# A change to a kernel

A Trainium2 kernel in Tile for eight cores. Each change is traced through the code before it is run; then its result is given, and at the end why.

## The inputs

From the reference program:

~~~python
kernel_name = 'mk_cond_resid_d4_seqx_r2_4bebe5'
~~~

The reference program's inputs, by name, type and shape, before any split over the cores:

~~~text
x: bfloat16 [32, 128, 2048]
cond_128: bfloat16 [32, 128]
fside_S_0: bfloat16 [128]
L0_cond_W0: bfloat16 [128, 128]
L0_cond_b0: bfloat16 [128]
L0_cond_W1: bfloat16 [128, 128]
L0_cond_b1: bfloat16 [128]
L0_cond_W2: bfloat16 [128, 8]
L0_cond_b2: bfloat16 [8]
L0_cond_weight: bfloat16 [8, 128, 128, 1]
L0_cond_bias_k: bfloat16 [8, 128]
L1_cond_weight: bfloat16 [128, 32, 9]
L1_cond_c_weight: bfloat16 [128, 128]
L2_cond_W0: bfloat16 [128, 128]
L2_cond_b0: bfloat16 [128]
L2_cond_W1: bfloat16 [128, 128]
L2_cond_b1: bfloat16 [128]
L2_cond_W2: bfloat16 [128, 8]
L2_cond_b2: bfloat16 [8]
L2_cond_weight: bfloat16 [8, 128, 128, 1]
L2_cond_bias_k: bfloat16 [8, 128]
L3_cond_W0: bfloat16 [128, 128]
L3_cond_b0: bfloat16 [128]
L3_cond_W1: bfloat16 [128, 128]
L3_cond_b1: bfloat16 [128]
L3_cond_W2: bfloat16 [128, 8]
L3_cond_b2: bfloat16 [8]
L3_cond_weight: bfloat16 [8, 128, 128, 1]
L3_cond_bias_k: bfloat16 [8, 128]
~~~

## The kernel

This version passes the check below.

~~~python
from concourse import mybir, bass
from concourse.libnrt import PhysicalAddress, get_dma_mask_from_physical, logical_to_physical_core_id
from concourse.masks import make_identity
BF = mybir.dt.bfloat16
F32 = mybir.dt.float32
ACT = mybir.ActivationFunctionType
ALU = mybir.AluOpType
AX = mybir.AxisListType
ET = mybir.EngineType
NB = 4
H = 2048
X0 = 272
X1 = 1040
CH = [(0, 256), (256, 256), (512, 512), (1024, 512), (1536, 512)]
ROUNDS = [(0, 0, 256), (0, 256, 256), (0, 512, 512), (0, 1024, 512), (0, 1536, 512),
          (1, 0, 512), (1, 512, 512), (1, 1024, 1024),
          (2, 0, 1024), (2, 1024, 1024), (3, 0, 1024), (3, 1024, 1024)]
ENGINES_TO_RANK0 = 3 * 16 + 4 * 8
NETS = {0: "L0", 2: "L2", 3: "L3"}
def input_shard_spec():
    return {
        "x": (("core_a", "core_b", "hbm"), None, None),
        "cond_128": (("core_a", "core_b", "hbm"), None),
    }
def kernel(tc, ins, outs):
    nc = tc.nc
    x, out = ins["x"], outs[0]
    V, S, T, G = nc.vector, nc.scalar, nc.tensor, nc.gpsimd
    with (
        tc.sbuf_pool(name="sbuf", bufs=1) as P,
        tc.sbuf_pool(name="work", bufs=3) as W,
        tc.psum_pool(name="ps", bufs=8) as PS,
        nc.allow_non_contiguous_dma(reason="a transposed 4 x 128 load and columns"),
        tc.manual_schedule(engines={ET.PE, ET.Activation, ET.DVE, ET.Pool, ET.SP}),
    ):
        recv = [P.tile([128, 7, n], BF, name=f"recv{i}") for i, (_, _, n) in enumerate(ROUNDS)]
        mine = [P.tile([128, H], BF, name=f"mine{b}") for b in range(NB)]
        def bank(name, dtype=F32):
            return PS.tile([128, 512 if dtype == F32 else 1024], dtype, name=name, tag="p")
        zero = P.tile([128, 512], BF, name="zero")
        V.memset(zero[:], 0.0)
        ident = P.tile([128, 128], BF, name="ident")
        dummy = P.tile([128, 1], BF, name="dummy")
        S.activation(dummy[:], zero[:, 0:1], ACT.Gelu)
        onesK = P.tile([128, 128], BF, name="onesK")
        V.memset(onesK[:], 1.0 / 256)
        xt = P.tile([128, NB, H + 2], BF, name="xt")
        V.memset(xt[:, :, 0:1], 0.0)
        V.memset(xt[:, :, H + 1 : H + 2], 0.0)
        Z = P.tile([128, NB, 2, H + 8], BF, name="Z")
        V.memset(Z[:, :, :, 0:4], 0.0)
        V.memset(Z[:, :, :, H + 3 : H + 8], 0.0)
        wd = P.tile([128, 10, 2, 32], BF, name="wd")
        V.memset(wd[:, 9, :, :], 0.0)
        E2 = P.tile([128, NB, 136], BF, name="E2")
        V.memset(E2[:], 0.0)
        bk = {g: P.tile([128, 128], BF, name=f"bk_{g}") for g in NETS}
        for g in NETS:
            V.memset(bk[g][:], 0.0)
        mask16 = P.tile([128, 16], BF, name="mask16")
        mask64 = P.tile([128, 128], BF, name="mask64")
        V.memset(mask64[:, 64:128], 0.0)
        gm = P.tile([128, 2], F32, name="gm")
        def load(eng, name, shape, src):
            t = P.tile(shape, BF, name=name)
            eng.dma_start(out=t[:], in_=src)
            return t
        col = lambda k: ins[k][:].unsqueeze(1)
        wview = lambda n: ins[f"{n}_cond_weight"][:, :, :, :].rearrange("k (h l) i one -> (k h) (l i one)", l=8)
        w0, w1, w2, b0, b1, b2, wt = ({} for _ in range(7))
        def lw0(e, g): w0[g] = load(e, f"w0_{g}", [128, 128], ins[f"{NETS[g]}_cond_W0"][:, :])
        def lw1(e, g): w1[g] = load(e, f"w1_{g}", [128, 128], ins[f"{NETS[g]}_cond_W1"][:, :])
        def lw2(e, g): w2[g] = load(e, f"w2_{g}", [128, 8], ins[f"{NETS[g]}_cond_W2"][:, :])
        def lb0(e, g): b0[g] = load(e, f"b0_{g}", [128, 1], col(f"{NETS[g]}_cond_b0"))
        def lb1(e, g): b1[g] = load(e, f"b1_{g}", [128, 1], col(f"{NETS[g]}_cond_b1"))
        def lb2(e, g): b2[g] = load(e, f"b2_{g}", [128, 8], ins[f"{NETS[g]}_cond_b2"][:].unsqueeze(0).broadcast_to([128, 8]))
        def lwt(e, g): wt[g] = load(e, f"wt_{g}", [128, 1024], wview(NETS[g]))
        def lbk(e, g): e.dma_start(out=bk[g][:].rearrange("(k h) c -> k h c", h=16)[:, 0, :], in_=ins[f"{NETS[g]}_cond_bias_k"][:, :])
        Y = nc.sync
        condT = load(Y, "condT", [128, NB], ins["cond_128"][:, :].rearrange("b d -> d b"))
        lw0(Y, 0)
        lw1(Y, 0)
        lw2(Y, 0)
        lb2(Y, 0)
        lw0(Y, 2)
        lw0(Y, 3)
        lwt(Y, 0)
        lw1(Y, 2)
        lw1(Y, 3)
        wn = load(Y, "wn", [128, 288], ins["L1_cond_weight"][:, :, :].rearrange("o i t -> o (i t)"))
        lw2(Y, 2)
        lw2(Y, 3)
        Y.dma_start(out=xt[:, 0, 1 : 1 + X0], in_=x[0][:, 0:X0])
        lwt(Y, 3)
        lwt(Y, 2)
        Y.dma_start(out=xt[:, 0, 1 + X0 : 1 + X1], in_=x[0][:, X0:X1])
        lbk(Y, 2)
        lbk(Y, 3)
        Y.dma_start(out=xt[:, 0, 1 + X1 : 1 + H], in_=x[0][:, X1:H])
        Y.dma_start(out=xt[:, 1, 1 : 1 + H], in_=x[1])
        Y.dma_start(out=xt[:, 2:4, 1 : 1 + H], in_=x[2:4, :, :].rearrange("b c h -> c b h"))
        lb0(G, 0)
        lb1(G, 0)
        G.affine_select(out=ident[:], in_=zero[:, 0:128], compare_op=ALU.not_equal, fill=1.0, base=0, pattern=[[-1, 128]],
                        channel_multiplier=1)
        lb0(G, 2)
        lb0(G, 3)
        lb1(G, 2)
        lb1(G, 3)
        lb2(G, 2)
        lb2(G, 3)
        lbk(G, 0)
        cwn = load(G, "cwn", [128, 128], ins["L1_cond_c_weight"][:, :])
        fs = load(G, "fs", [128, 1], col("fside_S_0"))
        maskk = P.tile([128, 8], F32, name="maskk")
        with nc.allow_low_precision(reason="sums of one 1 and zeros"):
            V.tensor_reduce(out=maskk[:], in_=ident[:].rearrange("p (k j) -> p k j", j=16), axis=AX.X, op=ALU.add)
            V.tensor_reduce(out=mask16[:], in_=ident[:].rearrange("p (k j) -> p j k", j=16), axis=AX.X, op=ALU.add)
            V.tensor_reduce(out=mask64[:, 0:64], in_=ident[:].rearrange("p (k j) -> p j k", j=64), axis=AX.X, op=ALU.add)
        V.tensor_reduce(out=gm[:], in_=maskk[:].rearrange("p (a g j) -> p g a j", g=2, j=2), axis=AX.XY, op=ALU.add)
        w2h = {g: P.tile([128, 8], BF, name=f"w2h{g}") for g in NETS}
        def prep_w(g):
            V.tensor_scalar(out=w2h[g][:], in0=w2[g][:], scalar1=0.5, scalar2=None, op0=ALU.mult)
        def fill(k, n=128):
            for _ in range(k):
                T.matmul(junk[:, 0:n], lhsT=zero[:, 0:128], rhs=zero[:, 0:n], start=True, stop=True)
        def mm_h(ps, ws, g, rhs):
            T.matmul(ps, lhsT=ws[g][:], rhs=rhs, start=True, stop=True)
        def mm_lg(lg, g, h2, bs):
            n = len(bs)
            for i, b in enumerate(bs):
                T.matmul(lg[:, i, :], lhsT=h2[:, b : b + 1].broadcast_to([128, 128]), rhs=w2h[g][:], start=i == 0, stop=False)
            T.matmul(lg, lhsT=onesK[:], rhs=b2[g][:].unsqueeze(1).broadcast_to([128, n, 8]), start=False, stop=True)
        def soft_max(lg, n, tag):
            mx = P.tile([128, n], F32, name=f"mx{tag}")
            V.reduce_max(out=mx[:], in_=lg, axis=AX.X)
            return mx
        def soft_tanh(lg, mx, n, tag):
            th = P.tile([128, n, 8], F32, name=f"th{tag}")
            if n <= 2:
                for i in range(n):
                    S.activation(th[:, i, :], lg[:, i, :], ACT.Tanh, scale=-1.0, bias=mx[:, i : i + 1])
            else:
                V.tensor_tensor(out=th[:], in0=lg, in1=mx[:].unsqueeze(2).broadcast_to([128, n, 8]), op=ALU.subtract)
                S.activation(th[:], th[:], ACT.Tanh, scale=-1.0)
            return th
        def soft_r(th, n, tag):
            rr = P.tile([128, n, 8], F32, name=f"rr{tag}")
            V.tensor_scalar(out=rr[:], in0=th[:], scalar1=1.0, scalar2=None, op0=ALU.add)
            V.reciprocal(out=rr[:], in_=rr[:])
            return rr
        def soft_own(rr, n, tag):
            own = P.tile([128, n], F32, name=f"own{tag}")
            tmp = P.tile([128, n, 8], F32, name=f"tmp{tag}")
            if n <= 2:
                for i in range(n):
                    V.scalar_tensor_tensor(out=tmp[:, i, :], in0=rr[:, i, :], scalar=-0.5, in1=maskk[:], op0=ALU.add, op1=ALU.mult,
                                           accum_out=own[:, i : i + 1])
            else:
                V.scalar_tensor_tensor(out=tmp[:], in0=rr[:], scalar=-0.5, in1=maskk[:].unsqueeze(1).broadcast_to([128, n, 8]),
                                       op0=ALU.add, op1=ALU.mult)
                V.reduce_sum(out=own[:], in_=tmp[:], axis=AX.X)
            return own
        def soft_sum(rr, n, tag):
            rs = P.tile([128, n], F32, name=f"rs{tag}")
            V.reduce_sum(out=rs[:], in_=rr[:], axis=AX.X)
            V.tensor_scalar(out=rs[:], in0=rs[:], scalar1=-4.0, scalar2=None, op0=ALU.add)
            V.reciprocal(out=rs[:], in_=rs[:])
            return rs
        def spread(dst, own, n):
            if n == 1:
                V.tensor_scalar(out=dst[:, 0, :], in0=mask16[:], scalar1=own, scalar2=None, op0=ALU.mult)
            else:
                V.tensor_tensor(out=dst, in0=own.unsqueeze(2).broadcast_to([128, n, 16]),
                                in1=mask16[:].unsqueeze(1).broadcast_to([128, n, 16]), op=ALU.mult)
        view8 = lambda t, n: t[:, 0 : 8 * n].rearrange("p (b k) -> p b k", k=8)
        E2v = E2[:, :, 7:135].rearrange("p b (j e) -> p b j e", e=8)[:, :, :, 0]
        L0 = P.tile([128, NB, 16], BF, name="L0")
        L3 = P.tile([128, NB, 16], BF, name="L3")
        BT = P.tile([128, NB, 128], BF, name="BT")
        c0 = P.tile([128, 2, NB], F32, name="c0")
        cw = P.tile([128, 5, 128], BF, name="cw")
        cwc = P.tile([128, 128], BF, name="cwc")
        cb = P.tile([128, NB], F32, name="cb")
        A2 = P.tile([128, NB, 128], BF, name="A2")
        A3T = P.tile([128, NB, 128], BF, name="A3T")
        MT = P.tile([128, NB, 128], BF, name="MT")
        a2 = P.tile([128, NB], BF, name="a2")
        a3 = P.tile([128, NB], F32, name="a3")
        d = P.tile([128, NB], F32, name="d")
        h1 = {g: P.tile([128, NB], BF, name=f"h1_{g}") for g in NETS}
        h2 = {g: P.tile([128, NB], BF, name=f"h2_{g}") for g in NETS}
        def agg_t(dst, g, rhs):
            for l in range(8):
                T.matmul(dst[..., l], lhsT=wt[g][:, 128 * l : 128 * l + 128], rhs=rhs, start=True, stop=True)
        def agg_n(dst, b):
            for l in range(8):
                T.matmul(dst, lhsT=E2[:, b, 7 - l : 135 - l], rhs=wt[2][:, 128 * l : 128 * l + 128], start=(l == 0), stop=(l == 7))
        def plus_i(dst, src, r):
            V.scalar_tensor_tensor(out=dst, in0=src, scalar=r, in1=ident[:], op0=ALU.mult, op1=ALU.add)
        STEPS = [(b, j) for b in range(NB) for j in range(len(CH))]
        zps, yps, y1s, ops = {}, {}, {}, {}
        def span(i):
            b, j = STEPS[i]
            h0, n = CH[j]
            lo = 3 if j == 0 else h0 + 8
            hi = H + 4 if j == len(CH) - 1 else h0 + n + 8
            return b, j, h0, n, lo, hi
        def s1(i):
            if i >= len(STEPS):
                return
            b, j, h0, n, lo, hi = span(i)
            zp = zps[i] = [bank("zp0"), bank("zp1")]
            for q in range(2):
                for s in range(2):
                    T.matmul(zp[q][64 * s : 64 * s + 64, 0 : hi - lo], lhsT=BT[:, b, 64 * q : 64 * q + 64],
                             rhs=xt[:, b, lo - 3 + s : hi - 3 + s], start=True, stop=True)
        def addb(eng, dst, src, bias):
            if eng is S:
                S.activation(dst, src, ACT.Identity, bias=bias)
            else:
                V.tensor_scalar(out=dst, in0=src, scalar1=bias, scalar2=None, op0=ALU.add)
        def zev(i, engs):
            if i >= len(STEPS):
                return
            b, j, h0, n, lo, hi = span(i)
            zp = zps[i]
            for q in range(2):
                addb(engs[q], Z[:, b, q, lo:hi], zp[q][:, 0 : hi - lo], c0[:, q, b : b + 1])
            if j == 0:
                if b == 0:
                    G.memset(Z[0:64, b, :, 3:4], 0.0)
                else:
                    S.activation(Z[0:64, b, :, 3:4], zero[0:64, 0:2].unsqueeze(2), ACT.Copy)
            if j == len(CH) - 1:
                S.activation(Z[64:128, b, :, H + 3 : H + 4], zero[64:128, 0:2].unsqueeze(2), ACT.Copy)
        def conv(i):
            b, j, h0, n, lo, hi = span(i)
            yp = yps[i] = bank("yp")
            for p in range(5):
                for q in range(2):
                    T.matmul(yp[64 * q : 64 * q + 64, 0:n], lhsT=cw[:, p, 64 * q : 64 * q + 64],
                             rhs=Z[:, b, q, h0 + 2 * p : h0 + 2 * p + n], start=(p == 0), stop=(p == 4))
        def halves(engs, n):
            return [(engs[0], 0, n)] if len(engs) == 1 else [(engs[0], 0, n // 2), (engs[1], n // 2, n)]
        def y1ev(i, engs):
            b, j, h0, n, lo, hi = span(i)
            y1 = y1s[i] = W.tile([128, 512], BF, name="y1")
            for e, u, v in halves(engs, n):
                addb(e, y1[:, u:v], yps[i][:, u:v], cb[:, b : b + 1])
        def s3(i):
            if i < 0:
                return
            b, j, h0, n, lo, hi = span(i)
            op = ops[i] = bank("op")
            for q in range(2):
                T.matmul(op[64 * q : 64 * q + 64, 0:n], lhsT=MT[:, b, 64 * q : 64 * q + 64], rhs=y1s[i][:, 0:n], start=True, stop=True)
        def oev(i, engs):
            if i < 0:
                return
            b, j, h0, n, lo, hi = span(i)
            for e, u, v in halves(engs, n):
                addb(e, mine[b][:, h0 + u : h0 + v], ops[i][:, u:v], d[:, b : b + 1])
        ALL = [0, 1, 2, 3]
        junk = bank("junk")
        fill(5, 512)
        sa = bank("sa")
        mm_h(sa[:, 0:4], w0, 0, condT[:])
        S.activation(h1[0][:], sa[:, 0:4], ACT.Gelu, bias=b0[0][:])
        fill(3)
        mm_h(sa[:, 4:8], w1, 0, h1[0][:])
        S.activation(h2[0][:], sa[:, 4:8], ACT.Gelu, bias=b1[0][:])
        prep_w(0)
        fill(3)
        la = bank("la")
        lg0 = view8(la, 4)
        mm_lg(lg0, 0, h2[0], ALL)
        mx0 = soft_max(lg0, NB, "0")
        th0 = soft_tanh(lg0, mx0, NB, "0")
        fill(9)
        rr0 = soft_r(th0, NB, "0")
        own0 = soft_own(rr0, NB, "0")
        spread(L0[:], own0[:], NB)
        rs0 = soft_sum(rr0, NB, "0")
        sb, sc = bank("sb"), bank("sc")
        for g, t in ((2, sb), (3, sc)):
            mm_h(t[:, 0:4], w0, g, condT[:])
            S.activation(h1[g][:], t[:, 0:4], ACT.Gelu, bias=b0[g][:])
        for g, t in ((2, sb), (3, sc)):
            mm_h(t[:, 4:8], w1, g, h1[g][:])
            S.activation(h2[g][:], t[:, 4:8], ACT.Gelu, bias=b1[g][:])
        ap0 = bank("ap0")
        agg_t(ap0[:].rearrange("p (b h l) -> p b h l", b=NB, l=8), 0, L0[:])
        def make_bt(b):
            plus_i(BT[:, b, :], ap0[:, 128 * b : 128 * b + 128], rs0[:, b : b + 1])
        prep_w(2)
        prep_w(3)
        make_bt(0)
        fill(12)
        wn3 = wn[:].rearrange("o (i t) -> o t i", t=9)
        S.activation(wd[:, 0:9, 0, :], wn3, ACT.Copy, scale=gm[:, 0:1])
        S.activation(wd[:, 0:9, 1, :], wn3, ACT.Copy, scale=gm[:, 1:2])
        lb0_, lbr = bank("lb0"), bank("lbr")
        lgb, lgbr = view8(lb0_, 2), view8(lbr, 6)
        mm_lg(lgb[:, 0:1, :], 2, h2[2], [0])
        mm_lg(lgb[:, 1:2, :], 3, h2[3], [0])
        mxb = soft_max(lgb, 2, "b")
        thb = soft_tanh(lgb, mxb, 2, "b")
        cpb = sa[:, 16:24].rearrange("p (q b) -> p q b", q=2)
        for q in range(2):
            for s in range(2):
                T.matmul(cpb[64 * s : 64 * s + 64, q, :], lhsT=bk[0][:, 64 * q : 64 * q + 64], rhs=L0[:, :, 0], start=True, stop=True)
        V.tensor_tensor(out=c0[:], in0=cpb, in1=rs0[:].unsqueeze(1).broadcast_to([128, 2, NB]), op=ALU.mult)
        tps = [bank("tpa"), bank("tpb")]
        for p in range(5):
            t = tps[p // 3][:, 128 * (p % 3) : 128 * (p % 3) + 128]
            T.matmul(t, lhsT=wd[:, 2 * p : 2 * p + 2, :, :].rearrange("o s g i -> o (s g i)"), rhs=ident[:], start=True, stop=p != 2)
            if p == 2:
                T.matmul(t, lhsT=mask64[:], rhs=ident[:], start=False, stop=True)
        rrb = soft_r(thb, 2, "b")
        S.activation(cw[:, 0:3, :], tps[0][:, 0:384].rearrange("p (t o) -> p t o", o=128), ACT.Copy)
        S.activation(cw[:, 3:5, :], tps[1][:, 0:256].rearrange("p (t o) -> p t o", o=128), ACT.Copy)
        s1(0)
        tq = bank("tq", BF)
        T.transpose(tq[:, 0:128], cwn[:], ident[:])
        fill(4)
        ownb = soft_own(rrb, 2, "b")
        spread(L3[:, 0:1, :], ownb[:, 1:2], 1)
        spread(E2v[:, 0:1, :], ownb[:, 0:1], 1)
        zev(0, (S, S))
        V.tensor_copy(out=cwc[:], in_=tq[:, 0:128])
        rsb = soft_sum(rrb, 2, "b")
        pa, pb, pc = bank("pa"), bank("pb"), bank("pc")
        agg_t(pb[:, 0:128].rearrange("p (h l) -> p h l", l=8), 3, L3[:, 0, :])
        plus_i(A3T[:, 0, :], pb[:, 0:128], rsb[:, 1:2])
        agg_n(pa[:, 0:128], 0)
        plus_i(A2[:, 0, :], pa[:, 0:128], rsb[:, 0:1])
        T.matmul(sa[:, 24:28], lhsT=cwc[:], rhs=condT[:], start=True, stop=True)
        S.activation(cb[:], sa[:, 24:28], ACT.Identity, bias=fs[:])
        conv(0)
        T.matmul(pc[:, 0:1], lhsT=bk[2][:], rhs=E2[:, 0:1, 7], start=True, stop=True)
        T.matmul(pc[:, 1:2], lhsT=bk[3][:], rhs=L3[:, 0:1, 0], start=True, stop=True)
        T.matmul(pa[:, 128:256], lhsT=A2[:, 0, :], rhs=A3T[:, 0, :], start=True, stop=True)
        y1ev(0, (V,))
        S.activation(MT[:, 0, :], pa[:, 128:256], ACT.Copy)
        V.tensor_tensor(out=a2[:, 0:1], in0=pc[:, 0:1], in1=rsb[:, 0:1], op=ALU.mult)
        V.tensor_tensor(out=a3[:, 0:1], in0=pc[:, 1:2], in1=rsb[:, 1:2], op=ALU.mult)
        s1(1)
        zev(1, (S, S))
        T.matmul(pc[:, 8:9], lhsT=A3T[:, 0, :], rhs=a2[:, 0:1], start=True, stop=True)
        V.tensor_tensor(out=d[:, 0:1], in0=pc[:, 8:9], in1=a3[:, 0:1], op=ALU.add)
        s3(0)
        oev(0, (V,))
        def rest():
            mx = soft_max(lgbr, 6, "br")
            yield
            th = soft_tanh(lgbr, mx, 6, "br")
            yield
            rr = P.tile([128, 6, 8], F32, name="rrbr")
            V.tensor_scalar(out=rr[:], in0=th[:], scalar1=1.0, scalar2=None, op0=ALU.add)
            yield
            V.reciprocal(out=rr[:], in_=rr[:])
            yield
            r = P.tile([128, 6], F32, name="rsbr")
            V.reduce_sum(out=r[:], in_=rr[:], axis=AX.X)
            own = soft_own(rr, 6, "br")
            yield
            V.tensor_scalar(out=r[:], in0=r[:], scalar1=-4.0, scalar2=None, op0=ALU.add)
            spread(E2v[:, 1:4, :], own[:, 0:3], 3)
            spread(L3[:, 1:4, :], own[:, 3:6], 3)
            V.reciprocal(out=r[:], in_=r[:])
            yield
            p3 = bank("a3r")
            agg_t(p3[:, 0:384].rearrange("p (b h l) -> p b h l", b=3, l=8), 3, L3[:, 1:4, :])
            T.matmul(p3[:, 384:387], lhsT=bk[2][:], rhs=E2[:, 1:4, 7], start=True, stop=True)
            T.matmul(p3[:, 392:395], lhsT=bk[3][:], rhs=L3[:, 1:4, 0], start=True, stop=True)
            yield
            V.tensor_tensor(out=a2[:, 1:4], in0=p3[:, 384:387], in1=r[:, 0:3], op=ALU.mult)
            V.tensor_tensor(out=a3[:, 1:4], in0=p3[:, 392:395], in1=r[:, 3:6], op=ALU.mult)
            plus_i(A3T[:, 1, :], p3[:, 0:128], r[:, 3:4])
            yield
            plus_i(A3T[:, 2, :], p3[:, 128:256], r[:, 4:5])
            plus_i(A3T[:, 3, :], p3[:, 256:384], r[:, 5:6])
            yield
            p2 = bank("a2r")
            for b in range(1, NB):
                agg_n(p2[:, 128 * b - 128 : 128 * b], b)
            yield
            plus_i(A2[:, 1, :], p2[:, 0:128], r[:, 0:1])
            yield
            plus_i(A2[:, 2, :], p2[:, 128:256], r[:, 1:2])
            plus_i(A2[:, 3, :], p2[:, 256:384], r[:, 2:3])
            yield
            p = bank("mtr")
            for b in range(1, NB):
                T.matmul(p[:, 128 * b - 128 : 128 * b], lhsT=A2[:, b, :], rhs=A3T[:, b, :], start=True, stop=True)
                T.matmul(p[:, 384 + b : 385 + b], lhsT=A3T[:, b, :], rhs=a2[:, b : b + 1], start=True, stop=True)
            S.activation(MT[:, 1:NB, :], p[:, 0:384].rearrange("p (b o) -> p b o", b=3), ACT.Copy)
            V.tensor_tensor(out=d[:, 1:4], in0=p[:, 385:388], in1=a3[:, 1:4], op=ALU.add)
        bg = rest()
        more = lambda k=1: [next(bg, None) for _ in range(k)]
        N = len(STEPS)
        conv(1)
        s1(2)
        y1ev(1, (S,))
        zev(2, (S, V))
        mm_lg(lgbr[:, 0:3, :], 2, h2[2], [1, 2, 3])
        mm_lg(lgbr[:, 3:6, :], 3, h2[3], [1, 2, 3])
        s3(1)
        oev(1, (V,))
        s1(3)
        zev(3, (S, S))
        more(2)
        for i in range(2, N):
            conv(i)
            y1ev(i, (V,))
            more()
            if i > 2:
                s3(i - 1)
                oev(i - 1, (V,))
            if i == 2:
                make_bt(1)
                more()
            if i in (4, 5):
                make_bt(i - 2)
            more()
            s1(i + 2)
            zev(i + 2, (S, S))
            more(2 if i == 5 else 1)
        s3(N - 1)
        oev(N - 1, (V,))
        outv = out[:, :, :].rearrange("(r b) p n -> b p r n", b=NB)
        with tc.collective(
            replica_groups=[list(range(8))], shared_outs=[t[:] for t in recv], sems=len(ROUNDS)
        ) as cc:
            for arm in tc.SwitchCoreId([ET.Pool, ET.SP], n=512):
                rank = arm.logical % 8
                if rank == 0:
                    cc.wait_entry_barrier(synchronizes=[recv[0][:]])
                    for i, (b, h0, n) in enumerate(ROUNDS):
                        nc.sync.dma_start(out=out[b][:, h0 : h0 + n], in_=mine[b][:, h0 : h0 + n])
                        cc.wait_inc(cc.sems[i], ENGINES_TO_RANK0, acquire=[recv[i][:]])
                        nc.sync.dma_start(out=outv[b][:, 1:8, h0 : h0 + n], in_=recv[i][:])
                else:
                    dst = logical_to_physical_core_id(arm.logical - rank, arm.node_id_4 & 1, trn_type="TRN2")
                    mask = get_dma_mask_from_physical(arm.pa.phys, dst)
                    assert bin(mask).count("1") == (16 if rank < 4 else 8), (rank, mask)
                    for i, (b, h0, n) in enumerate(ROUNDS):
                        cc.remote_dma(
                            recv[i][:, rank - 1, :], mine[b][:, h0 : h0 + n], remote_sem=cc.sems[i],
                            pid=PhysicalAddress.from_phys(dst).pnc, routing_id=arm.pa.rid, dma_engine_mask=mask,
                        )
~~~

## The check

Each version is built for the chip and then run in the instruction-level simulator with its race detector on. The run must end, and the outputs must be finite and agree with the reference within bounds. A version can fail by a data race, a semaphore race, a deadlock, NaN or inf, wrong values, a read of memory that it has not written, or a refusal by the build. The simulator fills memory that was never written with NaN and refuses most reads of bytes that still belong to an earlier tile. Tile gives a tile its slot at its first write; tiles of one tag take their slots in the order in which the code first writes them, while other ready work may be reordered; a deadlock over slots is found when the kernel is built.

## Change 1, to the kernel above

~~~diff
--- before.py
+++ after.py
@@ -1,4 +1,5 @@
-from concourse import mybir, bass
+from contextlib import ExitStack
+from concourse import mybir
 from concourse.libnrt import PhysicalAddress, get_dma_mask_from_physical, logical_to_physical_core_id
 from concourse.masks import make_identity
 BF = mybir.dt.bfloat16
@@ -11,10 +12,11 @@
 H = 2048
 X0 = 272
 X1 = 1040
-CH = [(0, 256), (256, 256), (512, 512), (1024, 512), (1536, 512)]
-ROUNDS = [(0, 0, 256), (0, 256, 256), (0, 512, 512), (0, 1024, 512), (0, 1536, 512),
-          (1, 0, 512), (1, 512, 512), (1, 1024, 1024),
-          (2, 0, 1024), (2, 1024, 1024), (3, 0, 1024), (3, 1024, 1024)]
+CH = [[256, 256, 256, 256, 512, 512]] + 3 * [[256, 512, 512, 512, 256]]
+STEPS = [(b, sum(c[:j]), n, j == 0, j == len(c) - 1) for b, c in enumerate(CH) for j, n in enumerate(c)]
+ROUNDS = [(0, 0, 256), (0, 256, 256), (0, 512, 256), (0, 768, 256), (0, 1024, 512), (0, 1536, 512),
+          (1, 0, 768), (1, 768, 512), (1, 1280, 768),
+          (2, 0, 1280), (2, 1280, 768), (3, 0, 1280), (3, 1280, 768)]
 ENGINES_TO_RANK0 = 3 * 16 + 4 * 8
 NETS = {0: "L0", 2: "L2", 3: "L3"}
 def input_shard_spec():
@@ -31,6 +33,7 @@
         tc.sbuf_pool(name="work", bufs=3) as W,
         tc.psum_pool(name="ps", bufs=8) as PS,
         nc.allow_non_contiguous_dma(reason="a transposed 4 x 128 load and columns"),
+        ExitStack() as stack,
         tc.manual_schedule(engines={ET.PE, ET.Activation, ET.DVE, ET.Pool, ET.SP}),
     ):
         recv = [P.tile([128, 7, n], BF, name=f"recv{i}") for i, (_, _, n) in enumerate(ROUNDS)]
@@ -118,6 +121,7 @@
             V.tensor_reduce(out=mask16[:], in_=ident[:].rearrange("p (k j) -> p j k", j=16), axis=AX.X, op=ALU.add)
             V.tensor_reduce(out=mask64[:, 0:64], in_=ident[:].rearrange("p (k j) -> p j k", j=64), axis=AX.X, op=ALU.add)
         V.tensor_reduce(out=gm[:], in_=maskk[:].rearrange("p (a g j) -> p g a j", g=2, j=2), axis=AX.XY, op=ALU.add)
+        cc = stack.enter_context(tc.collective(replica_groups=[list(range(8))], shared_outs=[t[:] for t in recv], sems=len(ROUNDS)))
         w2h = {g: P.tile([128, 8], BF, name=f"w2h{g}") for g in NETS}
         def prep_w(g):
             V.tensor_scalar(out=w2h[g][:], in0=w2[g][:], scalar1=0.5, scalar2=None, op0=ALU.mult)
@@ -198,18 +202,14 @@
                 T.matmul(dst, lhsT=E2[:, b, 7 - l : 135 - l], rhs=wt[2][:, 128 * l : 128 * l + 128], start=(l == 0), stop=(l == 7))
         def plus_i(dst, src, r):
             V.scalar_tensor_tensor(out=dst, in0=src, scalar=r, in1=ident[:], op0=ALU.mult, op1=ALU.add)
-        STEPS = [(b, j) for b in range(NB) for j in range(len(CH))]
         zps, yps, y1s, ops = {}, {}, {}, {}
         def span(i):
-            b, j = STEPS[i]
-            h0, n = CH[j]
-            lo = 3 if j == 0 else h0 + 8
-            hi = H + 4 if j == len(CH) - 1 else h0 + n + 8
-            return b, j, h0, n, lo, hi
+            b, h0, n, first, last = STEPS[i]
+            return b, h0, n, 3 if first else h0 + 8, H + 4 if last else h0 + n + 8
         def s1(i):
             if i >= len(STEPS):
                 return
-            b, j, h0, n, lo, hi = span(i)
+            b, h0, n, lo, hi = span(i)
             zp = zps[i] = [bank("zp0"), bank("zp1")]
             for q in range(2):
                 for s in range(2):
@@ -223,19 +223,19 @@
         def zev(i, engs):
             if i >= len(STEPS):
                 return
-            b, j, h0, n, lo, hi = span(i)
+            b, h0, n, lo, hi = span(i)
             zp = zps[i]
             for q in range(2):
                 addb(engs[q], Z[:, b, q, lo:hi], zp[q][:, 0 : hi - lo], c0[:, q, b : b + 1])
-            if j == 0:
+            if lo == 3:
                 if b == 0:
                     G.memset(Z[0:64, b, :, 3:4], 0.0)
                 else:
                     S.activation(Z[0:64, b, :, 3:4], zero[0:64, 0:2].unsqueeze(2), ACT.Copy)
-            if j == len(CH) - 1:
+            if hi == H + 4:
                 S.activation(Z[64:128, b, :, H + 3 : H + 4], zero[64:128, 0:2].unsqueeze(2), ACT.Copy)
         def conv(i):
-            b, j, h0, n, lo, hi = span(i)
+            b, h0, n, lo, hi = span(i)
             yp = yps[i] = bank("yp")
             for p in range(5):
                 for q in range(2):
@@ -244,21 +244,21 @@
         def halves(engs, n):
             return [(engs[0], 0, n)] if len(engs) == 1 else [(engs[0], 0, n // 2), (engs[1], n // 2, n)]
         def y1ev(i, engs):
-            b, j, h0, n, lo, hi = span(i)
+            b, h0, n, lo, hi = span(i)
             y1 = y1s[i] = W.tile([128, 512], BF, name="y1")
             for e, u, v in halves(engs, n):
                 addb(e, y1[:, u:v], yps[i][:, u:v], cb[:, b : b + 1])
         def s3(i):
             if i < 0:
                 return
-            b, j, h0, n, lo, hi = span(i)
+            b, h0, n, lo, hi = span(i)
             op = ops[i] = bank("op")
             for q in range(2):
                 T.matmul(op[64 * q : 64 * q + 64, 0:n], lhsT=MT[:, b, 64 * q : 64 * q + 64], rhs=y1s[i][:, 0:n], start=True, stop=True)
         def oev(i, engs):
             if i < 0:
                 return
-            b, j, h0, n, lo, hi = span(i)
+            b, h0, n, lo, hi = span(i)
             for e, u, v in halves(engs, n):
                 addb(e, mine[b][:, h0 + u : h0 + v], ops[i][:, u:v], d[:, b : b + 1])
         ALL = [0, 1, 2, 3]
@@ -410,43 +410,38 @@
         oev(1, (V,))
         s1(3)
         zev(3, (S, S))
-        more(2)
         for i in range(2, N):
             conv(i)
             y1ev(i, (V,))
-            more()
             if i > 2:
                 s3(i - 1)
                 oev(i - 1, (V,))
-            if i == 2:
+            s1(i + 2)
+            zev(i + 2, (S, S))
+            if i == 3:
                 make_bt(1)
                 more()
-            if i in (4, 5):
-                make_bt(i - 2)
-            more()
-            s1(i + 2)
-            zev(i + 2, (S, S))
-            more(2 if i == 5 else 1)
+            if i in (6, 7):
+                make_bt(i - 4)
+            if i > 3:
+                more(2)
         s3(N - 1)
         oev(N - 1, (V,))
         outv = out[:, :, :].rearrange("(r b) p n -> b p r n", b=NB)
-        with tc.collective(
-            replica_groups=[list(range(8))], shared_outs=[t[:] for t in recv], sems=len(ROUNDS)
-        ) as cc:
-            for arm in tc.SwitchCoreId([ET.Pool, ET.SP], n=512):
-                rank = arm.logical % 8
-                if rank == 0:
-                    cc.wait_entry_barrier(synchronizes=[recv[0][:]])
-                    for i, (b, h0, n) in enumerate(ROUNDS):
-                        nc.sync.dma_start(out=out[b][:, h0 : h0 + n], in_=mine[b][:, h0 : h0 + n])
-                        cc.wait_inc(cc.sems[i], ENGINES_TO_RANK0, acquire=[recv[i][:]])
-                        nc.sync.dma_start(out=outv[b][:, 1:8, h0 : h0 + n], in_=recv[i][:])
-                else:
-                    dst = logical_to_physical_core_id(arm.logical - rank, arm.node_id_4 & 1, trn_type="TRN2")
-                    mask = get_dma_mask_from_physical(arm.pa.phys, dst)
-                    assert bin(mask).count("1") == (16 if rank < 4 else 8), (rank, mask)
-                    for i, (b, h0, n) in enumerate(ROUNDS):
-                        cc.remote_dma(
-                            recv[i][:, rank - 1, :], mine[b][:, h0 : h0 + n], remote_sem=cc.sems[i],
-                            pid=PhysicalAddress.from_phys(dst).pnc, routing_id=arm.pa.rid, dma_engine_mask=mask,
-                        )
+        for arm in tc.SwitchCoreId([ET.Pool, ET.SP], n=512):
+            rank = arm.logical % 8
+            if rank == 0:
+                cc.wait_entry_barrier(synchronizes=[recv[0][:]])
+                for i, (b, h0, n) in enumerate(ROUNDS):
+                    nc.sync.dma_start(out=out[b][:, h0 : h0 + n], in_=mine[b][:, h0 : h0 + n])
+                    cc.wait_inc(cc.sems[i], ENGINES_TO_RANK0, acquire=[recv[i][:]])
+                    nc.sync.dma_start(out=outv[b][:, 1:8, h0 : h0 + n], in_=recv[i][:])
+            else:
+                dst = logical_to_physical_core_id(arm.logical - rank, arm.node_id_4 & 1, trn_type="TRN2")
+                mask = get_dma_mask_from_physical(arm.pa.phys, dst)
+                assert bin(mask).count("1") == (16 if rank < 4 else 8), (rank, mask)
+                for i, (b, h0, n) in enumerate(ROUNDS):
+                    cc.remote_dma(
+                        recv[i][:, rank - 1, :], mine[b][:, h0 : h0 + n], remote_sem=cc.sems[i],
+                        pid=PhysicalAddress.from_phys(dst).pnc, routing_id=arm.pa.rid, dma_engine_mask=mask,
+                    )
~~~

### Trace

1. Diff, in order.
- Imports: `bass` goes, `ExitStack` arrives.
- `CH` becomes per-batch lists, `STEPS` moves to module level with fields (b, h0, n, first, last), and `ROUNDS` grows from 12 to 13. This sets the shapes of `recv` and the count of `cc.sems`.
- `ExitStack() as stack` is entered before `tc.manual_schedule`, and `cc` is entered right after `gm`.
- `span`, `s1`, `zev`, `conv`, `y1ev`, `s3` and `oev` take the new tuple. They touch `Z`, `xt`, `mine` and tag "p".
- The main loop drops `more(2)` before it, moves `make_bt` to i = 3, 6, 7 and makes `more` sparser. It touches `BT`, `ap0`, and the generator's writes of `A2`, `A3T`, `MT`, `d`.
- The tail loses its `with` and one indent level.

2. Names. Is `bass` still used? The printed body uses `mybir`, `PhysicalAddress` and the two mask helpers, and no `bass.` occurs. `sum(c[:j])` runs at module level inside a comprehension whose names b, c, j, n are all bound there. That closes.

3. Steps in numbers. Batch 0: h0 = 0, 256, 512, 768, 1024, 1536 with n = 256, 256, 256, 256, 512, 512, total 2048, as steps 0 to 5. Batches 1 to 3: h0 = 0, 256, 768, 1280, 1792 with n = 256, 512, 512, 512, 256, total 2048. Batch 1 is steps 6 to 10, batch 2 is 11 to 15, batch 3 is 16 to 20, so N = 21.

4. Does a chunk exceed a bank? First step: lo = 3, hi = 264, width 261. Middle: h0 = 256, n = 512, lo 264, hi 776, width 512. Last of batch 1: lo 1800, hi 2052, width 252. Last of batch 0: lo 1544, hi 2052, width 508. All are at most 512 fp32 columns, one 2 KiB bank. The `xt` read ends at hi - 3 + 1 = 2050 = H + 2, the tile's edge. `conv` reads `Z` up to h0 + 8 + n, which is exactly hi of the same step, or inside `Z`'s memset tail on the last step. `lo == 3` and `hi == H + 4` pick the same steps as before, since h0 + 8 is never 3 and h0 + n + 8 is never H + 4 on a step that is not the last of its batch.

5. `ROUNDS`. Batch 0: 256 × 4, 512, 512. Batch 1: 768, 512, 768. Batches 2 and 3: 1280, 768. Each batch sums to 2048 and the offsets are contiguous. The `recv` total is 7 × 8192 elements, unchanged. `sems=len(ROUNDS)` gives 13, and both arms index `cc.sems[i]` over the same list. `recv[i]` is [128, 7, n] with the same n. These close.

6. The early `cc`. All `recv` tiles exist before it, and `w2h` and the later tiles are allocated inside it. The stack now exits after `manual_schedule` exits, a changed nesting. Whether the builder objects is not decided by any printed line; the remote writes, waits and barrier keep their text.

7. `BT`. `s1(i + 2)` first reads batch 1 at i = 4 (step 6). `make_bt(1)` is issued at i = 3, after `s1(5)`. Batch 2 is first read at i = 9 and `make_bt(2)` comes at i = 6. Batch 3 is first read at i = 14 and `make_bt(3)` comes at i = 7. Each write precedes its read in code order, so Tile places the wait.

8. PSUM slots. `ap0` now lives until i = 7. Could eight slots run out? At i = 6 the held tiles are `ap0`, `a3r` (segment 7), then `yp`, `op` and two `zp`. `lbr` is last read in segment 2 at i = 4. In the loop the peak that must coexist is `ap0`, `lbr` or `a3r`, one `yp`, one `op`, two `zp`: six. Every short-lived tile's reader follows only matmuls that stand earlier on PE. In the passing code `ap0` already outlived more than eight later "p" tiles, so the slots are not a strict rotation. No cycle appears.

9. Now the generator `rest()`. Its segments, split at the yields:
1. max
2. tanh
3. `rr` + 1
4. reciprocal
5. `reduce_sum` and `own`
6. spreads and `r`
7. `a3r` matmuls
8. `a2`, `a3`, `A3T[1]`
9. `A3T[2]`, `A3T[3]`
10. `a2r` matmuls
11. `A2[1]`
12. `A2[2]`, `A2[3]`
13. `mtr` matmuls, then `S.activation(MT[:, 1:NB, :], ...)` and `V.tensor_tensor(out=d[:, 1:4], ...)`

`MT` and `d` for batches 1 to 3 are written only in segment 13.

10. How far has it run when batch 1 needs it? The new loop has `if i == 3: make_bt(1); more()` and `if i > 3: more(2)`, both at the end of the trip. The count after i = 2 is 0; after 3, 1; after 4, 3; after 5, 5; after 6, 7; after 7, 9; after 8, 11; after 9, 13. Segment 13 is emitted at the end of trip 9.

11. Who reads `MT[:, 1, :]` first? `s3(i - 1)` stands near the top of the trip. At i = 7 it is `s3(6)`, and `STEPS[6]` has b = 1. It issues `T.matmul(op..., lhsT=MT[:, b, 64 * q : 64 * q + 64], ...)` with b = 1, and then `oev(6, (V,))` adds `d[:, 1:2]`. By then only segments 1 to 7 have been emitted, so not even `A3T[1]` exists. `s3(7)` at i = 8 and `s3(8)` at i = 9 read the same bytes, also ahead of the end of trip 9.

12. Does something else order or fill those bytes? Before segment 13 the only write to `MT` is `S.activation(MT[:, 0, :], ...)`, and to `d` it is `d[:, 0:1]`. Neither tile is memset. Tile derives dependencies from code order, so segment 13's write is made to wait for these reads instead of the reverse. This is no race: the early read is certain on every schedule. As a check, the old loop ran 2, then 6, 9, 12, 13 segments by i = 5, and its first batch 1 read was `s3(5)` at i = 6. The new cadence broke that relation.

13. What do the reads give? `MT` sits in pool `P` with bufs=1 under its own name, so no earlier tile holds its bytes. Memory never written is filled with NaN. The `lhsT` for step 6 is then NaN, and PE multiplies it with the finite `y1` into `op`. DVE adds a NaN `d[:, 1:2]` and stores into `mine[1][:, 0:256]`. That slice goes out with round (1, 0, 768). The build need not object, because tile `MT` already has its slot from the batch 0 write.

14. Remaining places. Steps 9 and 10 are handled at i = 10 and 11, after segment 13, so their `MT` and `d` are good; the damage is steps 6, 7 and 8. `W` with three `y1` slots still has each `y1` read one trip later. The tail is otherwise the same text.

15. Weighing. The certain fault is the read of `MT[:, 1, :]` and `d[:, 1:2]` two trips before their write, with no deadlock and no race ahead of it. The change in `cc` nesting is only a possible build complaint. Since the unwritten bytes hold NaN and belong to no earlier tile, the forecast is NaN appearing in `op` at step 6 and in the output of batch 1. The same fault might instead be reported as a read of unwritten memory.

Verdict before the run: it produces NaN or inf (chance of passing: 3 in 100).

### Result

The version read memory that it had not written, or went out of bounds.

~~~text
concourse.bass_interp.WorkerFailure: Worker process crashed during simulation: 1 (exit code 1), 2 (exit code 1), 3 (exit code 1), 4 (exit code 1), 5 (exit code 1), 6 (exit code 1), 7 (exit code 1), 8 (exit code 1)
Worker 1 raised RuntimeError: Attempt to read data for sbuf tensor MT_230 (id: 75) accessed memory that's uninitialized
(The other workers' errors are in this exception's `raised`, and on stderr.)
~~~

## Trying a fix

Steps 10 to 12 found it: the message's uninitialized `MT_230` is tile `MT`, whose batch 1 columns `s3(6)` reads at i = 7. All 13 segments must be emitted by the end of trip 6; one at i = 3 plus four per trip does that.

~~~diff
--- before.py
+++ after.py
@@ -425,5 +425,5 @@
                 make_bt(i - 4)
             if i > 3:
-                more(2)
+                more(4)
         s3(N - 1)
         oev(N - 1, (V,))
~~~

The count of segments becomes 1, 5, 9 and 13 after trips 3 to 6, so `MT` and `d` are written before `s3(6)` and `oev(6, (V,))`. The new risk is PSUM: `a2r` and `mtr` now fall in trip 6 while `ap0` is held. The readers of the other banks are already emitted, so eight slots suffice. The early entry of `cc` is already built, but its end was hidden by this fault, which leaves some doubt. Chance of passing: 85 in 100.

The patched version passed the check.

The pass confirms the order of `MT` and `d`, that eight PSUM slots suffice, and that the early `cc` holds to the end; it was not run on a chip. The patch cures the fault but gives up the change's pace of two segments per trip. "All 13 segments must be emitted by the end of trip 6" is too strict: the bound is before `s3(6)`, so calls ahead of it in trip 7 also qualify.

## Why change 1 failed

Tile takes its dependencies from code order, so a write emitted later cannot feed an earlier read. In the passing kernel 13 segments had run by the end of i = 5, before `s3(5)` at i = 6 read batch 1. A chip would be harmed too (not run): by the code, the matmul would take whatever bytes SBUF held.

The trace in hindsight. Cause right, reported kind wrong: the trace forecast NaN in an output, but the run stopped at the read itself. Steps 9 to 12 decided it; their counts recount correctly. Step 13 is false in "PE multiplies it with the finite `y1` into `op`": the simulator refused the read. Step 15 is false in "the forecast is NaN appearing in `op`"; its hedge, "a read of unwritten memory", is what happened. The `d` read was not reached, since `oev(6, (V,))` needs the refused matmul's `op`, so step 13 is also false in "DVE adds a NaN `d[:, 1:2]` and stores into `mine[1][:, 0:256]`" and in that slice going out. Step 6 left open whether the builder objects to the `cc` nesting; the failing version reached simulation and the patched version keeps that nesting and passes, so that doubt is settled.

To carry over. When a change alters how many generator segments a loop runs per trip, where in the trip they run, or which step starts a new batch, count the segments emitted before the first read of each batch's results. Compare that with the segment that writes them.
